# A change to a kernel

A Trainium2 kernel in raw Bass. Each change is traced through the code before it is run; then its result is given, and at the end why.

## The inputs

From the reference program:

~~~python
kernel_name = 'mk_gnn_resnorm_d2_gnn_r8_c708e9'
~~~

The reference program's inputs, by name, type and shape:

~~~text
x: float32 [12500, 128]
src: int32 [200000]
dst: int32 [200000]
edge_attr3_1x32: float32 [200000, 1, 32]
edge_type_5: int32 [200000]
edge_weight1: float32 [200000, 1]
L0_gnn_w1: float32 [640, 128]
L0_gnn_b1: float32 [640]
L0_gnn_g1: float32 [128]
L0_gnn_be1: float32 [128]
L0_gnn_w2: float32 [640, 128]
L0_gnn_b2: float32 [640]
L0_gnn_g2: float32 [128]
L0_gnn_be2: float32 [128]
L1_gnn_W_in: float32 [128, 128]
L1_gnn_Wf1: float32 [32, 128]
L1_gnn_bf1: float32 [128]
L1_gnn_Wf2: float32 [128, 128]
L1_gnn_bf2: float32 [128]
L1_gnn_Wo1: float32 [128, 128]
L1_gnn_bo1: float32 [128]
L1_gnn_Wo2: float32 [128, 128]
L1_gnn_bo2: float32 [128]
~~~

## The kernel

This version passes the check below. Parts that the changes do not touch are left out, as marked.

~~~python
import numpy as np
import concourse.bass as bass
from concourse import mybir
from contextlib import ExitStack
N, E, D, T, RBF = 12500, 200000, 128, 5, 32
EPS = 1e-5
P = 128
TD = T * D
WINDOW = 128
GROUP_TILES = 4
GROUP_EDGES = GROUP_TILES * P
HALF_TILES = 2 * GROUP_TILES
ITER_TILES = 2 * HALF_TILES
COLS_HALF = HALF_TILES * P
ITERS = -(-E // (ITER_TILES * P))
HALVES = 2 * ITERS + 2
TILES = ITERS * ITER_TILES
GATHER_SLOTS = 4
PAIRS = ITERS // 2
COLS = TILES + GATHER_SLOTS * HALF_TILES
GROUPS = TILES // GROUP_TILES
RANGE_PARTS = GROUPS // GROUP_TILES
BLOCKS = -(-N // P)
NPAD = BLOCKS * P
WIDE = 512
# ... lines 26 to 31 left out
SLOTS = 6
OUT_SLOTS = 8
TRANS_ITERS = BLOCKS // SLOTS
LOOP4Y = (CHUNKS - 1) // 4
HIGH = BLOCKS
# ... lines 37 to 40 left out
FIRST_ITERS = 56
GROUPS_IN = [FIRST_ITERS * GROUP_TILES, GROUPS - FIRST_ITERS * GROUP_TILES]
STEPS_IN = [g + BLOCKS - 1 for g in GROUPS_IN]
# ... lines 44 to 49 stand in the diff
STEP_COLS = STEPS + 7
FAR = 1.0e6
EXP_LN_SET = 6
assert ITERS % 2 == 0 and FIRST_ITERS % 2 == 0 and CHUNK_ITERS % 2 == 0
assert X_COLS * X_PARTS == N and X_COLS % BN_CHUNK == 0 and GROUPS % 4 == 0
assert FIRST_STEPS >= STEPS_IN[0] and FIRST_STEPS <= WIDE and HOT <= WIDE and 4 * LOOP4Y == CHUNKS - 1
def gnn_program(nc, dram, out):
    f32, bf16, i32, i16 = mybir.dt.float32, mybir.dt.bfloat16, mybir.dt.int32, mybir.dt.int16
    ALU, ACT, AX = mybir.AluOpType, mybir.ActivationFunctionType, mybir.AxisListType
    ds = bass.ds
    ctx = ExitStack()
    with ctx:
        def sb(name, shape, dt=f32):
            return ctx.enter_context(nc.sbuf_tensor(name, shape, dt))
        def pb(name, shape):
            return ctx.enter_context(nc.psum_tensor(name, shape, f32))
        def sem(name):
# ... lines 67 to 72 stand in the diff
        base_dram = nc.dram_tensor("group_base", (RANGE_PARTS, 4), i32).ap()
        span_dram = nc.dram_tensor("group_span", (RANGE_PARTS, 4), i32).ap()
        buf_x = sb("buf_x", [P, NBUF])
        buf_a = sb("buf_a", [P, NBUF])
        src_idx = sb("src_idx", [P, COLS], i32)
        msg_idx = sb("msg_idx", [P, COLS], i32)
        dst_local = sb("dst_local", [P, COLS])
        cutoff = sb("cutoff", [P, COLS])
        base_row = sb("base_row", [1, GROUPS + 4], i32)
        base_bc = sb("base_bc", [P, GROUPS], i32)
        span_bc = sb("span_bc", [P, GROUPS], i32)
        flag_f = sb("flag_f", [P, 1])
        flag_i = sb("flag_i", [P, 1], i32)
        idx_stage = sb("idx_stage", [P, GATHER_SLOTS, HALF_TILES], i32)
        edge_rows = sb("edge_rows", [P, 2 * HALF_TILES * ROW])
        onehot = sb("onehot", [P, 2, HALF_TILES, WINDOW])
        work = sb("work", [P, 10 * WIDE])
        x_onehot = sb("x_onehot", [P, GROUP_TILES, WIDE])
        x_rem = sb("x_rem", [P, GROUP_TILES])
# ... lines 92 to 97 stand in the diff
        b_types = [sb(f"b_types_{i}", [P, TD]) for i in range(2)]
        gamma = [sb(f"gamma_{i}", [P, 1]) for i in range(2)]
# ... lines 100 to 133 left out
        gathered = [[c.rearrange("p (t n) -> p t n", t=HALF_TILES) for c in (
# ... lines 135 to 138 left out
        out_rows = work[:, 0:SLOTS * TD].rearrange("p (q n) -> p q n", q=SLOTS)
# ... lines 140 to 161 left out
        step_group = dst_local[0:1, STEP_COLS:2 * STEP_COLS].bitcast(i32)
        step_column = src_high[0:1, 0:2 * STEP_COLS].bitcast(i32)
        x1_in = buf_a[:, 12 * WIDE:16 * WIDE].rearrange("p (q n) -> p q n", q=4)
        dst_groups = buf_a[0:RANGE_PARTS, 0:4 * GROUP_EDGES].bitcast(i32).rearrange("p (g n) -> p g n", g=4)
        dst_short = buf_a[0:RANGE_PARTS, 4 * GROUP_EDGES:6 * GROUP_EDGES].bitcast(i16)
        dst_tiles = onehot[:, :, :, :].rearrange("p h t n -> p (h t n)")[:, 0:COLS].bitcast(i32)
        src_split = onehot[:, :, :, :].rearrange("p h t n -> p (h t n)")[:, 0:COLS].bitcast(i32)
        type_tiles = edge_rows[:, 0:COLS].bitcast(i32)
        block_counts = [x_onehot[:, i, 0:HOT] for i in range(2)]
        block_ends, end_column = x_onehot[:, 2, 0:HOT], x_onehot[:, 3, 0:HIGH]
        step_reached = x_onehot[:, 3, HIGH:HIGH + (STEPS + 2) // 2].bitcast(bf16)
        iota_i = x_onehot[:, 0, :].bitcast(i32)
        range_f = x_onehot[0:RANGE_PARTS, 1, 0:8].rearrange("p (a g) -> p a g", a=2)
# ... lines 175 to 180 stand in the diff
        ps_z = [ps_a[0][:, j * WIDE:(j + 1) * WIDE] for j in range(2)]
        ps_w = [ps_a[1][:, j * WIDE:(j + 1) * WIDE] for j in range(2)]
# ... lines 183 to 193 left out
        s_range_in, s_edges_in, s_const_in = sem("range_in"), sem("edges_in"), sem("const_in")
        s_x_in = [sem(f"x_in_{i}") for i in range(X_PARTS)]
        s_iota, s_setup = sem("iota_made"), sem("setup_step")
        s_short, s_short_out = sem("rows_shortened"), sem("short_rows_out")
        s_range_out, s_range_back = sem("range_stored"), sem("range_back")
        s_parts_in, s_bias_split = sem("bias_rows_in"), sem("bias_split")
        s_bn, s_bn_sd = [sem(f"bn_step_{i}") for i in range(2)], [sem(f"bn_sd_{i}") for i in range(2)]
# ... lines 201 to 207 stand in the diff
        s_gather = [[sem(f"gathered_{h}_{j}") for j in range(2)] for h in range(GATHER_SLOTS)]
# ... lines 209 to 217 left out
        s_hout = sem("h_rows_out")
# ... lines 219 to 225 left out
        s_x1out, s_x1_in = sem("x1_out"), [sem(f"x1_in_{q}") for q in range(4)]
# ... lines 227 to 235 left out
        s_scat = [[sem(f"scattered_{h}_{j}") for j in range(2)] for h in range(2)]
# ... lines 237 to 242 left out
        s_fin, s_fin_out = [sem(f"final_ready_{i}") for i in range(2)], [sem(f"final_out_{q}") for q in range(OUT_SLOTS)]
        block = ctx.enter_context(nc.Block())
# ... lines 245 to 250 stand in the diff
            for i in range(X_PARTS):
                part = slice(i * X_COLS, (i + 1) * X_COLS if i < X_PARTS - 1 else NPAD)
# ... lines 253 to 257 left out
            sp.dma_start(wf1[0:RBF, :], dram["Wf1"]).then_inc(s_const_in, 16)
# ... lines 259 to 280 stand in the diff
            def load_ends(h, half):
                sp.dma_start(dst_bc[:, h, :], dst_flat[0:1, ds(half * COLS_HALF, COLS_HALF)].broadcast_to([P, COLS_HALF])
# ... lines 283 to 289 stand in the diff
                sp.wait_ge(s_hrow, m + (1 + SLOT2))
                sp.dma_start(htable[ds(m * WIDE, WIDE), :].rearrange("(b p) n -> p b n", p=P),
                             h_rows.rearrange("p (b n) -> p b n", b=4)).then_inc(s_hout, 16)
                sp.wait_ge(s_x1, m + (1 + SLOT2))
                sp.dma_start(x1_rows[ds(m * P, P), :], x1_stage).then_inc(s_x1out, 16)
            load_x(0)
# ... lines 296 to 301 stand in the diff
                store_chunk(m)
# ... lines 303 to 305 left out
            def load_bases(r):
                return nc.values_load_multi_w_load_instructions(
                    base_row[0:1, ds(r * 4, 4)], engines=[mybir.EngineType.SP], min_val=0, max_val=N - WINDOW,
                    skip_runtime_bounds_check_because="computed as a minimum with N - WINDOW")[1]
            bases = load_bases(0)
            flag = nc.sync.value_load(flag_i[0:1, 0:1], min_val=0, max_val=1)
# ... lines 312 to 314 left out
            def last_chunk():
                store_chunk(CHUNKS_IN)
                sp.wait_ge(s_hout, 16 * CHUNKS + 16)
                sp.wait_ge(s_x1out, 16 * CHUNKS + 16)
            def load_steps(k, j, n, used):
                groups = nc.values_load_multi_w_load_instructions(
                    step_group[0:1, ds(k, 4)], engines=[mybir.EngineType.SP], min_val=0,
                    max_val=(GROUPS - 1) * GROUP_EDGES, skip_runtime_bounds_check_because="computed from the sorted places")[1]
# ... lines 323 to 328 left out
            def refill(beyond):
# ... lines 330 to 351 left out
                for h in range(2):
                    for j in range(2):
                        sp.wait_ge(s_scat[h][j], 64 * FIRST_ITERS)
# ... lines 355 to 360 left out
            with sp.Else():
                sp.wait_ge(s_hout, 16 * CHUNKS_IN + 16)
# ... lines 363 to 365 left out
            for h in range(2):
                sp.wait_ge(s_f_in[h], 16 * (ITERS + 1))
                sp.wait_ge(s_edge_in[h], 16 * (ITERS + 1))
                sp.wait_ge(s_win_in[h], 32 * (ITERS + 1))
            for h in range(2):
                for j in range(2):
                    sp.wait_ge(s_scat[h][j], 64 * ITERS)
# ... lines 373 to 389 left out
            def store_rows(m, q, count):
                sp.wait_ge(s_fin[q % 2], count)
                sp.dma_start(out[ds(m * WIDE, WIDE), :].rearrange("(b p) n -> p b n", p=P),
                             final_rows[:, q, :].rearrange("p (b n) -> p b n", b=4)).then_inc(s_fin_out[q], 16)
# ... lines 394 to 402 left out
            for q in range(OUT_SLOTS):
                sp.wait_ge(s_fin_out[q], 16 * (len(range(q, CHUNKS, OUT_SLOTS)) + 1))
        @block.gpsimd
        def _(pool):
            nc.gpsimd.iota(iota_i, [[1, WIDE]], base=0, channel_multiplier=0).then_inc(s_iota, 1)
            nc.gpsimd.iota(part_i[:, :], [[0, 1]], base=0, channel_multiplier=1).then_inc(s_iota, 1)
# ... lines 409 to 423 stand in the diff
            nc.gpsimd.tensor_tensor(dst_groups, dst_groups,
# ... lines 425 to 439 left out
            for rnd in range(2):
                if rnd == 1:
# ... lines 442 to 448 stand in the diff
                    pool.wait_ge(s_tagged, r * 2 + (h + 1))
                    for j in range(2):
                        pool.wait_ge(s_msg, r * 4 + (2 * h + j + 1 + SLOT2))
                        pool.sem_inc(s_go, 1)
                        for t in range(j * GROUP_TILES, (j + 1) * GROUP_TILES):
                            nc.gpsimd.indirect_dma_start(
                                sorted_rows, bass.IndirectOffsetOnAxis(ap=idx_stage[:, h, t:t + 1], axis=0),
                                msg_rows[:, h, t, :], None,
                            ).then_inc(s_scat[h][j], 16)
            with pool.Fori(0, ITERS) as r:
                scatter_rows(r)
        @block.scalar
        def _(act):
            for rnd in range(2):
# ... lines 463 to 470 left out
                with act.Fori(0, TRANS_ITERS) as r:
                    for j in range(SLOTS):
# ... lines 473 to 478 stand in the diff
                for b in range(4):
# ... lines 480 to 524 left out
            def copy_y(m, s):
                act.wait_ge(s_fo, m + (1 + SLOT2))
                act.sem_inc(s_turn_act, 1)
# ... lines 528 to 540 left out
            def normalise(m, q, stored):
                act.wait_ge(s_fin_out[q], stored)
                act.sem_inc(s_turn_act, 1)
# ... lines 544 to 555 left out
        def _(dve):
            chain_sem, chain_at = None, 0
            def begin_chain(s, at=0):
                nonlocal chain_sem, chain_at
                chain_sem, chain_at = s, at
            def link(ins):
                nonlocal chain_at
                chain_at += 1
                ins.then_inc(chain_sem, 1)
                dve.wait_ge(chain_sem, chain_at)
# ... lines 566 to 569 left out
            link(nc.vector.tensor_scalar(range_i[:, 0, :], range_f[:, 0, :], float(N - WINDOW), None, ALU.min))
# ... lines 571 to 573 left out
            link(nc.vector.tensor_scalar(limits[:, 0:1], limits[:, 2:3], float(WIDE), float(-WIDE * (CHUNK_ITERS - 1)),
                                         ALU.mult, ALU.add))
            link(nc.vector.tensor_scalar(limits[:, 1:2], limits[:, 2:3], float(N), float(CHUNKS_IN * WIDE - WINDOW),
                                         ALU.mult, ALU.add))
            link(nc.vector.tensor_scalar(off_f[:, 0, :], range_i[:, 0, :], limits[:, 0:1], float(N), ALU.is_lt, ALU.mult))
            link(nc.vector.tensor_scalar(off_f[:, 1, :], range_i[:, 0, :], limits[:, 1:2], float(N), ALU.is_gt, ALU.mult))
            link(nc.vector.tensor_tensor(off_f[:, 0, :], off_f[:, 0, :], off_f[:, 1, :], ALU.max))
            link(nc.vector.tensor_tensor(range_i[:, 1, :], range_f[:, 1, :], off_f[:, 0, :], ALU.max))
# ... lines 582 to 589 stand in the diff
                dve.wait_ge(s_range_back, 48)
                link(nc.vector.tensor_tensor(dst_local[:, 0:TILES].rearrange("p (g t) -> p g t", t=GROUP_TILES),
                                             dst_tiles[:, 0:TILES].rearrange("p (g t) -> p g t", t=GROUP_TILES),
                                             base_bc[:, :].unsqueeze(2).broadcast_to([P, GROUPS, GROUP_TILES]),
                                             ALU.subtract))
                link(nc.vector.tensor_scalar(src_split, src_idx[:, :], 7, None, ALU.arith_shift_right))
# ... lines 596 to 626 left out
            def batch_norm(rnd):
# ... lines 628 to 636 left out
                link(nc.vector.tensor_tensor(bn_scale[:, :], gamma[rnd][:, :], bn_tmp[:, 1:2], ALU.mult))
                link(nc.vector.tensor_tensor(bn_tmp[:, 1:2], bn_scale[:, :], bn_mv[:, 0:1], ALU.mult))
                link(nc.vector.tensor_tensor(bn_shift[:, :], beta[rnd][:, :], bn_tmp[:, 1:2], ALU.subtract))
# ... lines 640 to 653 stand in the diff
            def build_onehot(p, it, h):
                shape = [P, HALF_TILES, WINDOW]
                nc.vector.tensor_tensor(
                    onehot[:, h, :, :], ps_iota.unsqueeze(1).broadcast_to(shape),
                    dst_local[:, ds(it * ITER_TILES + h * HALF_TILES, HALF_TILES)].unsqueeze(2).broadcast_to(shape),
                    ALU.is_equal).then_inc(s_onehot[p], 1)
            def build_high(p, it, h):
                shape = [P, HALF_TILES, HIGH]
                nc.vector.tensor_tensor(
                    high_hot[:, h, :, :].rearrange("p j (t n) -> p (j t) n", t=GROUP_TILES),
                    ps_iota[:, 0:HIGH].unsqueeze(1).broadcast_to(shape),
                    src_high[:, ds(it * ITER_TILES + h * HALF_TILES, HALF_TILES)].unsqueeze(2).broadcast_to(shape),
                    ALU.is_equal).then_inc(s_hot[p], 1)
            def pick_ranks(k, h, j, i):
                dve.wait_ge(s_ranked, k * 2 + (j + 1))
                dve.wait_ge(s_placed, k * 2 + (j + SLOT2))
                nc.vector.tensor_tensor(picked, ps_places, high_hot[:, h, j, :], ALU.mult).then_inc(s_picked, 1)
                dve.wait_ge(s_passed, k * 2 + (j + SLOT2))
                nc.vector.tensor_tensor(first_place[:, i, :], first_place[:, i, :], ps_total, ALU.add).then_inc(s_passed, 1)
                dve.wait_ge(s_picked, k * 2 + (j + 1))
                dve.wait_ge(s_placed_out, k + 1)
                nc.vector.tensor_reduce(place_stage[:, h, j * GROUP_TILES:(j + 1) * GROUP_TILES],
                                        picked.rearrange("p (t n) -> p t n", t=GROUP_TILES), AX.X,
                                        ALU.add).then_inc(s_placed, 1)
# ... lines 678 to 687 left out
            def first_places():
                begin_chain(s_first, 2)
                by_tile, by_block = "p (t n) -> p n t", "p (n t) -> p n t"
                for i in range(2):
# ... lines 692 to 699 left out
                    end = block_end[:, i:i + 1]
# ... lines 701 to 713 left out
            def step_table():
                begin_chain(s_table)
                dve.wait_ge(s_steps, 2)
                for i in range(2):
                    n, first = (FIRST_STEPS, STEPS_IN[1])[i], i * FIRST_STEPS
                    at, group = window_at[:, first:first + n], step_group[0:1, first:first + n]
# ... lines 720 to 728 left out
            def accumulate(p, acc, r, h, j, bases):
# ... lines 730 to 732 left out
                at = acc[:, ds(bases[2 * h + j], WINDOW)]
                nc.vector.tensor_tensor(at, at, ps_agg[j], ALU.add).then_inc(s_acc[p], 1)
            def beyond_window(p, acc, r, h):
                for j in range(2):
# ... lines 737 to 748 left out
                    with dve.Fori(0, WIDE_STEPS) as b:
# ... lines 750 to 758 left out
                        at = acc[:, ds(b * WIDE, WIDE)]
                        nc.vector.tensor_tensor(at, at, ps_extra[:, :], ALU.add)
                    nc.vector.drain()
            def load_bases(r):
                return nc.values_load_multi_w_load_instructions(
                    base_row[0:1, ds(r * 4, 4)], engines=[mybir.EngineType.DVE], min_val=0, max_val=N - WINDOW,
                    skip_runtime_bounds_check_because="computed as a minimum with N - WINDOW")[1]
            def y_chunk(m):
                dve.wait_ge(s_xt_in, m * 16 + 16)
                chunk = buf_x[:, ds(m * WIDE, WIDE)]
                nc.vector.scalar_tensor_tensor(out=chunk, in0=x_in, scalar=2.0, in1=chunk, op0=ALU.mult,
                                               op1=ALU.add).then_inc(s_y, 1)
# ... lines 771 to 774 left out
            def scale_rows(m):
# ... lines 776 to 781 left out
                dve.wait_ge(s_hout, m * 16 + 16)
                blocks = "p (b n) -> p b n"
                by_row = rstd.unsqueeze(2).broadcast_to([P, 4, D])
                nc.vector.tensor_tensor(h_rows.rearrange(blocks, b=4), ps_hrows.rearrange(blocks, b=4), by_row,
                                        ALU.mult).then_inc(s_hrow, 1)
                dve.wait_ge(s_x1out, m * 16 + 16)
                nc.vector.tensor_tensor(x1_stage.rearrange(blocks, b=4), ps_xrows.rearrange(blocks, b=4), by_row,
                                        ALU.mult).then_inc(s_x1, 1)
# ... lines 790 to 854 left out
            def round_pass(p):
# ... lines 856 to 860 left out
                dve.wait_ge(s_row_ready[p], BLOCKS + SLOT3)
# ... lines 862 to 873 left out
            batch_norm(0)
# ... lines 875 to 881 stand in the diff
            batch_norm(1)
# ... lines 883 to 885 left out
            def soft_half(k):
                for j in range(2):
                    dve.wait_ge(s_act, k * 6 + (6 + j))
                    nc.vector.scalar_tensor_tensor(out=soft[:, j, :], in0=ps_z[j], scalar=0.0,
                                                   in1=log_z[:, j, :], op0=ALU.max, op1=ALU.add).then_inc(s_soft, 1)
# ... lines 891 to 895 left out
            def stage_cutoff(it, h):
                nc.vector.tensor_copy(cut_stage[:, h, :],
                                      cutoff[:, ds(it * ITER_TILES + h * HALF_TILES, HALF_TILES)]).then_inc(s_cut, 1)
            def spread_beyond(r, h):
                with dve.Fori(0, 2) as j:
                    g = r * 4 + 2 * h + j
                    dst = dst_bc[:, h, ds(j * WIDE, WIDE)]
# ... lines 903 to 911 left out
                    with dve.Fori(0, BLOCKS) as b:
# ... lines 913 to 919 left out
                        at = h_edge[:, ds(j, 1), :].rearrange("p o n -> p (o n)")
                        nc.vector.tensor_tensor(at, at, ps_w[0], ALU.add).then_inc(s_xadd, 1)
# ... lines 922 to 930 left out
            def load_columns(k):
                return nc.values_load_multi_w_load_instructions(
                    step_column[0:1, ds(k, 4)], engines=[mybir.EngineType.DVE], min_val=0, max_val=NPAD - P,
                    skip_runtime_bounds_check_because="computed from the sorted places")[1]
            def add_segment(k, q, column, bank):
                dve.wait_ge(s_seg, k + (1 + STEP_SLOTS))
                dve.wait_ge(s_added, k + SLOT2)
                at = buf_x[:, ds(column, P)]
                nc.vector.tensor_tensor(at, at, ps_seg[bank], ALU.add).then_inc(s_added, 1)
            def convolution_step(r, first, beyond, adding=False, last_turn=False):
                for h in range(2):
# ... lines 942 to 965 left out
                    nc.vector.tensor_copy(msg_rows[:, h, :, D],
                                          src_idx[:, ds(r * ITER_TILES + h * HALF_TILES, HALF_TILES)]).then_inc(s_tagged, 1)
# ... lines 968 to 990 left out
            dve.wait_ge(s_placed_out, 2 * ITERS + SLOT2)
# ... lines 992 to 1030 left out
            def out_soft(m, s):
                dve.wait_ge(s_fact, m * 4 + 5)
                nc.vector.tensor_tensor(soft[:, s, :], log_z[:, s, :], relu_z[:, s, :], ALU.add).then_inc(s_fsoft, 1)
# ... lines 1034 to 1058 left out
            def normalise(m, q, stored):
                dve.wait_ge(s_fin_out[q], stored)
                for b in range(4):
                    last = nc.vector.tensor_scalar(final_rows[:, q, b * P:(b + 1) * P], buf_x[:, ds(m * WIDE + b * P, P)],
                                                   ln_mean[:, ds(m * 4 + b, 1)], ln_rstd[:, ds(m * 4 + b, 1)],
                                                   ALU.subtract, ALU.mult)
# ... lines 1065 to 1070 left out
        @block.tensor
        def _(pe):
# ... lines 1073 to 1083 stand in the diff
                pe.sem_inc(s, SLOT2)
            for s in (s_act, s_fact, s_xagg[2], s_xadd):
                pe.sem_inc(s, 1)
            pe.sem_inc(s_seg, STEP_SLOTS)
            pe.wait_ge(s_const_in, 17 * 16)
            def transform(rnd):
# ... lines 1090 to 1096 left out
                with pe.Fori(0, TRANS_ITERS) as r:
                    for j in range(SLOTS):
                        transform_block(r * SLOTS + j, j)
                for n in range(TRANS_ITERS * SLOTS, BLOCKS):
# ... lines 1101 to 1107 left out
            def count_blocks(k, h, i):
                pe.wait_ge(s_hot[0], k + 1)
# ... lines 1110 to 1116 stand in the diff
                    if j and between:
                        between()
# ... lines 1119 to 1125 stand in the diff
                        last = nc.tensor.matmul(ps_agg[j], rows_in_slot[:, j * GROUP_TILES + t, :], onehot[:, h, j * GROUP_TILES + t, :],
                                                start=(t == 0), stop=(t == GROUP_TILES - 1))
                    last.then_inc(s_agg[p], 1)
                if p == 0:
                    count_blocks(r * 2 + h, h, i)
                if beyond:
                    for j in range(2):
                        g = r * 4 + (2 * h + j)
                        with pe.Fori(0, WIDE_STEPS) as b:
                            pe.wait_ge(s_xoh[p], g * WIDE_STEPS + b + 1)
                            for t in range(GROUP_TILES):
                                last = nc.tensor.matmul(ps_extra[:, :], rows_in_slot[:, j * GROUP_TILES + t, :], x_onehot[:, t, :],
                                                        start=(t == 0), stop=(t == GROUP_TILES - 1))
                            last.then_inc(s_xagg[p], 1)
            def mean(m):
                pe.wait_ge(s_y, m + 1)
                pe.wait_ge(s_yc, m + SLOT2)
                nc.tensor.matmul(ps_mean, ones_d[:, :], buf_x[:, ds(m * WIDE, WIDE)], start=True, stop=True
                                 ).then_inc(s_mean, 1)
            def rows(m):
                pe.wait_ge(s_yc, m + (1 + SLOT2))
                pe.wait_ge(s_hrow, m + SLOT2)
                pe.wait_ge(s_x1, m + SLOT2)
                for b in range(4):
                    tile = slice(b * P, (b + 1) * P)
                    nc.tensor.matmul(ps_hrows[:, tile], centred[:, tile], w_in[:, :], start=True, stop=True)
# ... lines 1152 to 1188 stand in the diff
                    pe.wait_ge(s_first, 20)
                with pe.If(flag > 0):
# ... lines 1191 to 1199 left out
            mean(CHUNKS_IN)
# ... lines 1201 to 1215 left out
            def convolution_step(r, beyond, adding):
                for h in range(2):
# ... lines 1218 to 1246 left out
                    for j in range(2):
                        pe.wait_ge(s_soft, k * 2 + (j + 1 + SLOT2))
                        pe.wait_ge(s_msg, k * 2 + (j - 1 + SLOT2))
                        if beyond:
                            pe.wait_ge(s_xadd, (k * 2 + 2) * BLOCKS + 1)
# ... lines 1252 to 1275 left out
            pe.wait_ge(s_hcopy, 4 * ITERS + SLOT2)
# ... lines 1277 to 1306 left out
def kernel(**inputs):
    import concourse.bacc as bacc
    from concourse.bass_utils import run_bass_kernel_spmd
# ... lines 1310 to 1321 stand in the diff
        "first_w": np.array([[3.0 ** (P // 2 - p), 2 * 3.0 ** (P // 2 - p)] for p in range(P)], np.float32),
        "attr": np.ascontiguousarray(attr.reshape(HALVES, 2, GROUP_EDGES, RBF).transpose(0, 1, 3, 2)
                                     ).reshape(HALVES * 2 * RBF, GROUP_EDGES),
    }
    for i in (1, 2):
        arrays[f"w{i}T"] = np.ascontiguousarray(np.asarray(inputs[f"L0_gnn_w{i}"]).T)
        arrays[f"b{i}"] = np.asarray(inputs[f"L0_gnn_b{i}"]).reshape(1, TD)
        arrays[f"g{i}"] = np.asarray(inputs[f"L0_gnn_g{i}"]).reshape(D, 1)
        arrays[f"be{i}"] = np.asarray(inputs[f"L0_gnn_be{i}"]).reshape(D, 1)
    for name in ("W_in", "Wf1", "Wf2", "Wo1", "Wo2"):
        arrays[name] = np.asarray(inputs[f"L1_gnn_{name}"])
# ... lines 1333 to 1341 left out
~~~

## The check

Each version is built for the chip and then run in the instruction-level simulator with its race detector on. The run must end, and the outputs must be finite and agree with the reference within bounds. A version can fail by a data race, a semaphore race, a deadlock, NaN or inf, wrong values, a read of memory that it has not written, or a refusal by the build. The simulator fills memory that was never written with NaN and refuses most reads of bytes that still belong to an earlier tile.

## Change 1, to the kernel above

~~~diff
--- before.py
+++ after.py
@@ -44,6 +44,10 @@
 BESIDE = ITERS - FIRST_ITERS - 1
 CHUNKS_IN = CHUNKS - 1
 CHUNK_ITERS = ITERS - CHUNKS_IN
+PARTS = ((0, FIRST_ITERS), (FIRST_ITERS, ITERS))
+HELPED = [PAIRS, CHUNK_ITERS // 2]
+HELP_ROWS = P // 2
+HELP_TILE = HALF_TILES - 1
 FIRST_STEPS = BESIDE * STEP_SLOTS
 STEPS = FIRST_STEPS + STEPS_IN[1]
 STEP_LOOPS = (STEPS_IN[1] - 2) // STEP_SLOTS
@@ -67,6 +71,7 @@
             return ctx.enter_context(nc.semaphore(name))
         table = [nc.dram_tensor(f"messages_{i}", (NPAD, TD), f32).ap() for i in range(2)]
         htable = nc.dram_tensor("h_in", (NBUF, D), f32).ap()
+        help_rows = nc.dram_tensor("help_rows", (PAIRS + 1, P), i32).ap()
         x1_rows = nc.dram_tensor("x1_rows", (CHUNKS * P, WIDE), f32).ap()
         sorted_rows = nc.dram_tensor("sorted_rows", (TILES * P, ROW), f32).ap()
         dst_rows = nc.dram_tensor("dst_rows", (RANGE_PARTS + 1, 4 * GROUP_EDGES), i16).ap()
@@ -92,6 +97,7 @@
         h_stage = sb("h_stage", [P, 2, P])
         ones_d = sb("ones_d", [P, P])
         iota_f = sb("iota_f", [P, WIDE])
+        help_idx = [sb(f"help_idx_{e}", [1, HELP_ROWS], i32) for e in range(2)]
         part_i = sb("part_i", [P, 1], i32)
         part_f = sb("part_f", [P, 1])
         w_types = [sb(f"w_types_{i}", [P, TD]) for i in range(2)]
@@ -175,6 +181,7 @@
         range_i = x_onehot[0:RANGE_PARTS, 1, 8:16].bitcast(i32).rearrange("p (a g) -> p a g", a=2)
         off_f = x_onehot[0:RANGE_PARTS, 1, 16:24].rearrange("p (a g) -> p a g", a=2)
         limits = x_onehot[0:RANGE_PARTS, 1, 24:27]
+        help_src, help_type, help_made = (x_onehot[0:PAIRS + 1, 2, i * P:(i + 1) * P].bitcast(i32) for i in range(3))
         banks = pb("banks", [P, 8 * WIDE])
         ps_a = [banks[:, 2 * i * WIDE:2 * (i + 1) * WIDE] for i in range(3)]
         ps_b = [banks[:, (4 + i) * WIDE:(5 + i) * WIDE] for i in range(4)]
@@ -201,7 +208,11 @@
         s_h_ready = [sem(f"h_ready_{i}") for i in range(2)]
         s_mm_done = [sem(f"transform_done_{i}") for i in range(2)]
         s_row_ready = [sem(f"rows_ready_{i}") for i in range(2)]
-        s_row_out = [[sem(f"rows_out_{i}_{q}") for q in range(SLOTS)] for i in range(2)]
+        s_row_out = [sem(f"rows_out_{q}") for q in range(SLOTS)]
+        row_stores = [16 * len(range(q, BLOCKS, SLOTS)) for q in range(SLOTS)]
+        s_help_out = sem("help_rows_out")
+        s_help_idx = [sem(f"help_idx_in_{e}") for e in range(2)]
+        s_help = [[[sem(f"help_rows_in_{p}_{i}_{e}") for e in range(2)] for i in range(2)] for p in range(2)]
         s_clear = [sem(f"acc_cleared_{i}") for i in range(2)]
         s_turn = [sem(f"gather_turn_{i}") for i in range(2)]
         s_idx = [sem(f"idx_ready_{i}") for i in range(3)]
@@ -245,6 +256,26 @@
         SLOT2 = 2
         SLOT3 = 3
         RANGE_LINKS = 11
+        def load_help_indices(queue, e, pair):
+            queue.dma_start(help_idx[e][:, :], help_rows[ds(pair, 1), e * HELP_ROWS:(e + 1) * HELP_ROWS]
+                            ).then_inc(s_help_idx[e], 16)
+        def gather_by_queue(queue, e, p, engine):
+            for q in range(SLOTS):
+                queue.wait_ge(s_row_out[q], (p + 1) * row_stores[q] + 16)
+            source = table[p].rearrange("n (t d) -> (n t) d", t=T)
+            for i, (first, end) in enumerate(PARTS):
+                with queue.Fori(first // 2, min(end // 2, HELPED[p])) as r:
+                    queue.wait_ge(s_help_idx[e], r * 16 + 16 * (1 + p * HELPED[0]))
+                    queue.wait_ge(s_idx[p], r * GATHER_SLOTS + GATHER_SLOTS)
+                    for n in range(0, HELP_ROWS, 4):
+                        row = nc.values_load_multi_w_load_instructions(
+                            help_idx[e][0:1, n:n + 4], engines=[engine], min_val=0, max_val=NPAD * T - 1,
+                            skip_runtime_bounds_check_because="a row of the table by the ranges of src and etype")[1]
+                        for k in range(4):
+                            at = e * HELP_ROWS + n + k
+                            queue.dma_start(gathered[p][GATHER_SLOTS - 1][at:at + 1, HELP_TILE, :],
+                                            source[ds(row[k], 1), :]).then_inc(s_help[p][i][e], 16)
+                    load_help_indices(queue, e, r + 1)
         @block.sync
         def _(sp):
             sp.dma_start(dst_groups, dram["dst_groups"].rearrange("p (g n) -> p g n", g=4)).then_inc(s_range_in, 16)
@@ -259,22 +290,28 @@
             sp.dma_start(wf1[RBF:RBF + 1, :], dram["bf1"]).then_inc(s_const_in, 16)
             for t, name, n in ((b_types[0], "b1", TD), (b_types[1], "b2", TD)):
                 sp.dma_start(t[:, :], dram[name].broadcast_to([P, n])).then_inc(s_const_in, 16)
-            for t, name in ((type_tiles, "etype"), (src_idx[:, :], "src"), (dst_tiles, "dst"), (cutoff[:, :], "cutoff")):
+            for t, name in ((type_tiles, "etype"), (src_idx[:, :], "src"), (help_type, "help_type"), (help_src, "help_src"),
+                            (dst_tiles, "dst"), (cutoff[:, :], "cutoff")):
                 sp.dma_start(t, dram[name]).then_inc(s_edges_in, 16)
             dst_flat = dst_rows.rearrange("(o p) n -> o (p n)", o=1)
             for rnd in range(2):
                 def store_messages(n, q):
                     sp.wait_ge(s_row_ready[rnd], n + (1 + SLOT3))
-                    sp.dma_start(table[rnd][ds(n * P, P), :], out_rows[:, q, :]).then_inc(s_row_out[rnd][q], 16)
+                    sp.dma_start(table[rnd][ds(n * P, P), :], out_rows[:, q, :]).then_inc(s_row_out[q], 16)
                 with sp.Fori(0, TRANS_ITERS) as r:
                     for q in range(SLOTS):
                         store_messages(r * SLOTS + q, q)
                 for n in range(TRANS_ITERS * SLOTS, BLOCKS):
                     store_messages(n, n % SLOTS)
                 if rnd == 0:
+                    sp.wait_ge(s_setup, RANGE_LINKS + 3)
+                    sp.dma_start(help_rows, help_made).then_inc(s_help_out, 16)
+                    sp.wait_ge(s_help_out, 16)
+                    load_help_indices(sp, 0, 0)
                     sp.wait_ge(s_bias_split, 5)
                     for i in range(3):
                         sp.dma_start(bias_rows[i:i + 1, :, :], bias_parts[0:1, i, :, :]).then_inc(s_parts_in, 16)
+                    gather_by_queue(sp, 0, 0, mybir.EngineType.SP)
             def load_attributes(h, half):
                 sp.dma_start(f_sb[0:RBF, h, :, :], dram["attr"][ds(half * (2 * RBF), 2 * RBF), :]
                              .rearrange("(j r) n -> r j n", j=2)).then_inc(s_f_in[h], 16)
@@ -283,7 +320,7 @@
                              ).then_inc(s_edge_in[h], 16)
             sp.wait_ge(s_short_out, 32)
             for q in range(SLOTS):
-                sp.wait_ge(s_row_out[1][q], 16 * (len(range(q, BLOCKS, SLOTS)) + 1))
+                sp.wait_ge(s_row_out[q], 2 * row_stores[q] + 16)
             def load_x(m):
                 sp.dma_start(x_in, dram["xT"][:, ds(m * WIDE, WIDE)]).then_inc(s_xt_in, 16)
             def store_chunk(m):
@@ -296,6 +333,7 @@
             for h in range(2):
                 load_attributes(h, h)
                 load_ends(h, h)
+            gather_by_queue(sp, 0, 1, mybir.EngineType.SP)
             with sp.Fori(0, CHUNKS_IN) as m:
                 sp.wait_ge(s_y, m + 1)
                 load_x(m + 1)
@@ -409,15 +447,18 @@
             def gather_pass(p, source, last_wait):
                 for s, v in last_wait:
                     pool.wait_ge(s, v)
-                with pool.Fori(0, ITERS // 2) as r:
-                    for h in range(GATHER_SLOTS):
-                        pool.wait_ge(s_idx[p], r * GATHER_SLOTS + (h + 1))
-                        pool.sem_inc(s_turn[p], 1)
-                        for t in range(HALF_TILES):
-                            nc.gpsimd.indirect_dma_start(
-                                gathered[p][h][:, t, :], None, source,
-                                bass.IndirectOffsetOnAxis(ap=idx_stage[:, h, t:t + 1], axis=0),
-                            ).then_inc(s_gather[h][t // GROUP_TILES], 16)
+                for first, end, helped in ((0, HELPED[p], True), (HELPED[p], PAIRS, False)):
+                    if first < end:
+                        with pool.Fori(first, end) as r:
+                            for h in range(GATHER_SLOTS):
+                                pool.wait_ge(s_idx[p], r * GATHER_SLOTS + (h + 1))
+                                pool.sem_inc(s_turn[p], 1)
+                                by_queues = helped and h == GATHER_SLOTS - 1
+                                for t in range(HELP_TILE if by_queues else HALF_TILES):
+                                    nc.gpsimd.indirect_dma_start(
+                                        gathered[p][h][:, t, :], None, source,
+                                        bass.IndirectOffsetOnAxis(ap=idx_stage[:, h, t:t + 1], axis=0),
+                                    ).then_inc(s_gather[h][t // GROUP_TILES], 16)
             pool.wait_ge(s_setup, RANGE_LINKS)
             nc.gpsimd.dma_start(base_dram, range_i[:, 0, :]).then_inc(s_range_out, 16)
             nc.gpsimd.dma_start(span_dram, range_i[:, 1, :]).then_inc(s_range_out, 16)
@@ -442,7 +483,7 @@
                     pool.wait_ge(s_closed, 2)
                     nc.gpsimd.memset(buf_x[:, :], 0.0).then_inc(s_clear[1], 1)
                 gather_pass(rnd, table[rnd].rearrange("n (t d) -> (n t) d", t=T),
-                            [(s_row_out[rnd][q], 16 * (len(range(q, BLOCKS, SLOTS)) + 1)) for q in range(SLOTS)])
+                            [(s_row_out[q], (rnd + 1) * row_stores[q] + 16) for q in range(SLOTS)])
             def scatter_rows(r):
                 for h in range(2):
                     pool.wait_ge(s_idx[2], r * 2 + (h + 1))
@@ -473,6 +514,10 @@
                         normalised(r * SLOTS + j, j)
                 for n in range(TRANS_ITERS * SLOTS, BLOCKS):
                     normalised(n, n)
+                if rnd == 0:
+                    act.wait_ge(s_help_out, 16)
+                    load_help_indices(act, 1, 0)
+                gather_by_queue(act, 1, rnd, mybir.EngineType.Activation)
             def deviation(m):
                 act.wait_ge(s_rows, m + (1 + SLOT2))
                 act.wait_ge(s_sd, m + SLOT2)
@@ -582,8 +627,10 @@
             link(nc.vector.memset(eps_col[:, :], EPS))
             def set_up():
                 begin_chain(s_setup, RANGE_LINKS + 1)
-                dve.wait_ge(s_edges_in, 64)
+                dve.wait_ge(s_edges_in, 96)
                 link(nc.vector.scalar_tensor_tensor(out=msg_idx[:, :], in0=src_idx[:, :], scalar=float(T), in1=type_tiles,
+                                                    op0=ALU.mult, op1=ALU.add))
+                link(nc.vector.scalar_tensor_tensor(out=help_made, in0=help_src, scalar=float(T), in1=help_type,
                                                     op0=ALU.mult, op1=ALU.add))
                 for h in range(GATHER_SLOTS):
                     stage_indices(0, h, h)
@@ -640,14 +687,14 @@
             def message_rows(rnd):
                 def add_bias(n, q, stored):
                     dve.wait_ge(s_mm_done[rnd], n + (1 + SLOT2))
-                    dve.wait_ge(s_row_out[rnd][q], stored)
+                    dve.wait_ge(s_row_out[q], stored)
                     nc.vector.tensor_tensor(out_rows[:, q, :], ps_a[q % 3][:, 0:TD], b_types[rnd][:, :],
                                             ALU.add).then_inc(s_row_ready[rnd], 1)
                 with dve.Fori(0, TRANS_ITERS) as r:
                     for q in range(SLOTS):
-                        add_bias(r * SLOTS + q, q, r * 16 + 16)
+                        add_bias(r * SLOTS + q, q, r * 16 + (rnd * row_stores[q] + 16))
                 for n in range(TRANS_ITERS * SLOTS, BLOCKS):
-                    add_bias(n, n % SLOTS, 16 * (n // SLOTS + 1))
+                    add_bias(n, n % SLOTS, 16 * (n // SLOTS + 1) + rnd * row_stores[n % SLOTS])
             def stage_indices(p, half, slot):
                 rows = msg_idx if p < 2 else places
                 nc.vector.tensor_copy(idx_stage[:, slot, :], rows[:, ds(half * HALF_TILES, HALF_TILES)]).then_inc(s_idx[p], 1)
@@ -875,7 +922,7 @@
             message_rows(0)
             flag = set_up()
             for q in range(SLOTS):
-                dve.wait_ge(s_row_out[0][q], 16 * (len(range(q, BLOCKS, SLOTS)) + 1))
+                dve.wait_ge(s_row_out[q], row_stores[q] + 16)
             round_pass(0)
             dve.wait_ge(s_acc[0], GROUPS + SLOT2)
             node_stats(1, buf_a, CHUNKS_IN)
@@ -1073,11 +1120,9 @@
             for rnd in range(2):
                 pe.sem_inc(s_mm_done[rnd], SLOT2)
                 pe.sem_inc(s_row_ready[rnd], SLOT3)
-                for q in range(SLOTS):
-                    pe.sem_inc(s_row_out[rnd][q], 16)
             for p in range(2):
                 pe.sem_inc(s_acc[p], SLOT2)
-            for s in [s_hout, s_x1out] + s_fin_out:
+            for s in [s_hout, s_x1out] + s_row_out + s_fin_out:
                 pe.sem_inc(s, 16)
             for s in (s_yc, s_sd, s_rsd, s_rows, s_x1, s_hrow, s_soft, s_fsoft, s_msg, s_hcopy,
                       s_fz, s_fo, s_fy, s_added, s_count, s_passed, s_placed, s_placed_out):
@@ -1110,7 +1155,7 @@
                 for j in range(2):
                     last = nc.tensor.matmul(ps_counts[i], ones_b[:, :], high_hot[:, h, j, :], start=False, stop=False)
                 last.then_inc(s_count, 1)
-            def aggregate(p, r2, u, h, i, beyond, between=None):
+            def aggregate(p, r2, u, h, i, helped, beyond, between=None):
                 r = r2 * 2 + u
                 rows_in_slot = gathered[p][2 * u + h]
                 for j in range(2):
@@ -1119,7 +1164,15 @@
                     g = r * 4 + (2 * h + j)
                     if p == 1:
                         rank_edges(r * 2 + h, h, j, i)
-                    pe.wait_ge(s_gather[2 * u + h][j], r2 * (16 * GROUP_TILES) + 16 * GROUP_TILES * (1 + p * PAIRS))
+                    tiles = 16 * GROUP_TILES
+                    if 2 * (2 * u + h) + j < 2 * GATHER_SLOTS - 1:
+                        pe.wait_ge(s_gather[2 * u + h][j], r2 * tiles + tiles * (1 + p * PAIRS))
+                    elif helped:
+                        pe.wait_ge(s_gather[2 * u + h][j], r2 * (tiles - 16) + (tiles - 16) * (1 + p * PAIRS))
+                        for e in range(2):
+                            pe.wait_ge(s_help[p][i][e], r2 * (16 * HELP_ROWS) + 16 * HELP_ROWS * (1 - PARTS[i][0] // 2))
+                    else:
+                        pe.wait_ge(s_gather[2 * u + h][j], r2 * tiles + (tiles * (1 + PAIRS) - 16 * (PAIRS + HELPED[1])))
                     pe.wait_ge(s_onehot[p], r * 2 + (h + 1))
                     pe.wait_ge(s_acc[p], g + 1)
                     for t in range(GROUP_TILES):
@@ -1152,37 +1205,38 @@
                     last = nc.tensor.matmul(ps_xrows[:, tile], centred[:, tile], ident[:, :], start=True, stop=True)
                 last.then_inc(s_rows, 1)
             def count_round(beyond):
-                for i, (first, end) in enumerate(((0, FIRST_ITERS), (FIRST_ITERS, ITERS))):
+                for i, (first, end) in enumerate(PARTS):
                     pe.wait_ge(s_hot[0], 1)
                     nc.tensor.matmul(ps_counts[i], ident[:, :], first_place[:, i, :], start=True, stop=False)
                     with pe.Fori(first // 2, end // 2) as r2:
                         for u in range(2):
                             for h in range(2):
-                                aggregate(0, r2, u, h, i, beyond)
+                                aggregate(0, r2, u, h, i, True, beyond)
                     nc.tensor.matmul(ps_counts[i], ident[:, :], first_place[:, i, :], start=False, stop=True
                                      ).then_inc(s_closed, 1)
-            def rank_loop(first, end, i, beyond):
+            def rank_loop(first, end, i, helped, beyond):
                 with pe.Fori(first // 2, end // 2) as r2:
                     for u in range(2):
                         for h in range(2):
-                            aggregate(1, r2, u, h, i, beyond)
+                            aggregate(1, r2, u, h, i, helped, beyond)
             def rank_beyond():
-                rank_loop(0, FIRST_ITERS, 0, True)
-                rank_loop(FIRST_ITERS, ITERS, 1, True)
+                rank_loop(0, FIRST_ITERS, 0, True, True)
+                rank_loop(FIRST_ITERS, CHUNK_ITERS, 1, True, True)
+                rank_loop(CHUNK_ITERS, ITERS, 1, False, True)
                 with pe.Fori(0, CHUNKS_IN) as m:
                     mean(m)
                     rows(m)
             def rank_round():
-                rank_loop(0, FIRST_ITERS, 0, False)
-                rank_loop(FIRST_ITERS, CHUNK_ITERS, 1, False)
+                rank_loop(0, FIRST_ITERS, 0, True, False)
+                rank_loop(FIRST_ITERS, CHUNK_ITERS, 1, True, False)
                 with pe.Fori(CHUNK_ITERS // 2, PAIRS) as r2:
                     for u in range(2):
-                        aggregate(1, r2, u, 0, 1, False, lambda: mean(r2 * 2 + (u - CHUNK_ITERS)))
-                        aggregate(1, r2, u, 1, 1, False, lambda: rows(r2 * 2 + (u - CHUNK_ITERS)))
+                        aggregate(1, r2, u, 0, 1, False, False, lambda: mean(r2 * 2 + (u - CHUNK_ITERS)))
+                        aggregate(1, r2, u, 1, 1, False, False, lambda: rows(r2 * 2 + (u - CHUNK_ITERS)))
             for rnd in range(2):
                 transform(rnd)
                 if rnd == 0:
-                    pe.wait_ge(s_setup, RANGE_LINKS + 21)
+                    pe.wait_ge(s_setup, RANGE_LINKS + 22)
                     pe.wait_ge(s_parts_in, 48)
                     flag = nc.tensor.value_load(flag_i[0:1, 0:1], min_val=0, max_val=1)
                 else:
@@ -1310,12 +1364,16 @@
     def tiles(name, padding=0):
         a = np.asarray(inputs[name]).reshape(E)
         return np.ascontiguousarray(np.pad(a, (0, COLS * P - E), constant_values=padding).reshape(COLS, P).T)
+    def helped(name):
+        a = tiles(name, NPAD - 1 if name == "src" else 0)[:, 0:TILES].T.reshape(PAIRS, TILES // PAIRS, P)[:, -1, :]
+        return np.ascontiguousarray(np.concatenate([a, a[0:1]]))
     x = np.pad(np.asarray(inputs["x"]), ((0, NBUF - N), (0, 0)))
     dst = np.asarray(inputs["dst"])
     attr = np.pad(np.asarray(inputs["edge_attr3_1x32"]).reshape(E, RBF), ((0, HALVES * 2 * GROUP_EDGES - E), (0, 0)))
     arrays = {
         "xT": np.ascontiguousarray(x.T),
         "src": tiles("src", NPAD - 1), "dst": tiles("dst"), "etype": tiles("edge_type_5"), "cutoff": tiles("edge_weight1"),
+        "help_src": helped("src"), "help_type": helped("edge_type_5"),
         "dst_groups": np.pad(dst, (0, GROUPS * GROUP_EDGES - E), mode="edge").reshape(RANGE_PARTS, 4 * GROUP_EDGES),
         "src_groups": np.pad(np.asarray(inputs["src"]), (0, GROUPS * GROUP_EDGES - E), constant_values=NPAD - 1
                              ).reshape(RANGE_PARTS, 4 * GROUP_EDGES),
~~~

### Trace

1. The hunks, in order.
- Constants: PARTS, HELPED, HELP_ROWS, HELP_TILE.
- DRAM scratch `help_rows` (PAIRS + 1, P).
- SBUF `help_idx[0..1]`, [1, 64] i32.
- Views `help_src`, `help_type`, `help_made` in x_onehot plane 2.
- Semaphores: `s_row_out` goes from 12 to 6; `s_help_out`, two `s_help_idx` and eight `s_help` are new.
- `gather_by_queue`, called on SP and ACT, writes tile 7 of gather slot 3.
- SP: two more input loads, the `help_rows` store, first index load, two gather calls.
- Pool: slot 3 gathers 7 tiles while helped.
- ACT: index load and a gather call per round.
- DVE: edges wait 96, one more link, shifted `s_row_out` waits.
- PE: preset of `s_row_out`, new `aggregate` waits, setup wait 22.
- Host: `help_src` and `help_type` arrays.

2. Numbers. ITERS = ceil(200000/2048) = 98, PAIRS = 49, TILES = 1568, BLOCKS = 98, NPAD = 12544. CHUNKS is not printed; 12500/512 suggests 25, so CHUNKS_IN = 24, CHUNK_ITERS = 74, HELPED = [49, 37]. In pairs, PARTS is (0, 28) and (28, 49). The p=1 queue loops are (0, 28) and (28, 37).

3. Does the host pick the right tile? `helped` takes 1568 tiles as (49, 32, 128) and keeps index 31 of each pair. Slot 3, tile 7 is 3*8 + 7 = 31. The destination partition is `e * HELP_ROWS + n + k`, that is 0..63 for SP and 64..127 for ACT, the edge's own partition. Index 12543*5 + 4 = 62719 is the last table row. The values stay below 2^24, where the Trainium skill's vector page says fp32 arithmetic is exact. Source and destination are each one row of 128 floats. Indexing closes.

4. Who writes `help_idx` before it is read? Links start at 12; `msg_idx` makes 13 and `help_made` 14. SP waits `RANGE_LINKS + 3` = 14 before the `help_rows` store, then waits `s_help_out` 16 before loading; ACT waits the same. DVE waits 96 = 6*16 on `s_edges_in`, so both inputs have landed. PE's 21 becomes 22 for the extra link. Waits on `s_setup` or `s_edges_in` in lines left out cannot be checked.

5. Index counts: initial load gives 16; trip r waits `r*16 + 16*(1 + p*49)`. p=0: r=0 waits 16, r=28 waits 464, r=48 waits 784 = 49*16, then loads row 49. Row 49 copies row 0 (`a[0:1]`), which p=1 r=0 needs: wait 800 = 50 loads. p=1 r=36 waits 1376 = 86 loads, and its trailing load takes row 37, which exists and is never used. Only one load per e is outstanding. The overwrite of `help_idx` is issued on the sequencer that loaded the registers, after those loads whose values the row DMAs use. The counts close.

6. Could x_onehot plane 2 be overwritten while `help_made` is being stored? The beyond path writes all four planes from DVE, and slot 0's aggregate does not wait for `s_help`. But PE waits `s_parts_in` 48 before round 0, and SP issues those parts only after `sp.wait_ge(s_help_out, 16)`. An x_onehot write that follows `s_agg` is therefore ordered. Earlier uses printed are planes 0 and 1; the body of `set_up` after `src_split` is left out.

7. `s_row_out`: 17 stores for q = 0, 1 (272) and 16 for the others (256), plus one preset 16. Round 0 trip r waits `r*16 + 16`, and n=96 waits 272, meaning the 16 earlier stores of q=0. Full is 288. Round 1 trip 0 waits 272 + 16 = 288, n=96 waits 16*17 + 272 = 544, and full is 560 = 2*272 + 16. SP, ACT, Pool and DVE use matching full values. Can a round 1 increment arrive before a round 0 waiter has passed? Round 1 messages follow `batch_norm(1)`, after DVE has all round 0 accumulations; these need Pool's gathers and both queues' rows, each after its wait. No.

8. `s_gather` for slot 3, j=1: three tiles per helped pair, 48. p=0 r2=0 waits 48 and r2=48 waits 2352. p=1 r2=36 waits 36*48 + 48*50 = 4128 = 86*48. Unhelped r2=37 waits 37*64 + 64*50 - 16*86 = 4192 = 4128 + 64; r2=48 waits 4896 = 4128 + 12*64. The other seven half slots keep 64 per pair, and Pool's j=0 of slot 3 still has four tiles. These agree.

9. `s_help`: 64 rows*16 = 1024 per pair and e. i=0: r2=0 waits 1024, r2=27 waits 28672. i=1: 28*1024 + 1024*(1 - 28) = 1024; p=0 ends at 21504 and p=1 at 9*1024 = 9216. The DMA page of the Trainium skill warns that an intermediate count says nothing about which bytes landed when transfers share a semaphore. Each wait is for the full 64. Could pair r+1's rows fill pair r's count? The queue waits `s_idx[p]` at `r*4 + 4`, exactly Pool's threshold for slot 3. Pool already relies on that count alone to overwrite the slot, since `s_turn` is an increment; the staging order itself is in left-out lines. Nothing weaker is introduced.

10. Memory moved to SP and ACT: do they lack an order Pool had from its own program? At p=1 Pool waits `s_closed` 2 first, and the queues do not. Their `s_row_out` round 1 wait follows `dve.wait_ge(s_acc[0], GROUPS + SLOT2)`, so every round 0 read of the slots is over. `out_rows` in `work` is also done, because all six q are waited on. Which buffer slot 3 uses is left out. From pair 36 to 37 Pool takes back tile 7 after the same staging count.

11. Deadlock in round 0: SP and ACT trip r need staging that follows pair r-1; pair r-1 needs their trip r-1. PE's `s_parts_in` is issued before SP's gather. SP's round 1 stores come after round 0, where they were needed anyway. No cycle.

12. Deadlock in round 1: SP gathers after `load_x(0)` and the end loads, before `with sp.Fori(0, CHUNKS_IN) as m`. PE's `mean` and `rows` start at pair CHUNK_ITERS // 2 = 37, after the helped pairs 0..36. SP is free then. The rank_beyond split has the same boundary and its chunks follow.

13. ACT in round 1: does it owe anything during pairs 0..36? `dve.wait_ge(s_placed_out, k + 1)` in `pick_ranks` needs someone to free `place_stage`. The preset is SLOT2 = 2 and the index advances by 1, so this is a compute increment. Neighbouring `s_picked`, `s_passed` and `s_placed` are DVE's own semaphores and DVE waits on them, which fits `s_placed_out` as well; were ACT the incrementer after its gather, k=2 would stick. The incrementing line is left out. ACT's printed work, `deviation`, follows `s_rows`, from pair 37.

14. Legality: SBUF writes of one partition by plain HWDGE copies from SP and ACT are allowed, without cast. SBUF grows by 512 bytes a partition; semaphores by 5 net. Neither total can be formed.

15. Weighing: all printed counts agree in first, middle and last trips, and the host layout matches. The riskiest new access is the SP/ACT write to slot 3 tile 7, closed by `queue.wait_ge(s_idx[p], r * GATHER_SLOTS + GATHER_SLOTS)` on the producer side and the full `s_help` wait on PE. The residual doubt is in unseen lines, chiefly ACT's duties in round 1 and stale `s_setup` waits. The forecast is a pass.

Verdict before the run: it passes the check (chance of passing: 70 in 100).

### Result

The version failed with a semaphore race.

~~~text
SemaphoreRace: The program ends on core 0 but no engine of the core is ordered after these semaphore increments. Wait for each on core 0 before the program ends (a plain Pool drain also waits for Pool's own DMAs):
  semaphore $133 help_idx_in_0: SP (I-2220) (incremented it to 1392)
  semaphore $134 help_idx_in_1: Activation (I-6001) (incremented it to 1392)
~~~

## Trying a fix

The message names `help_idx_in_0` on SP and `help_idx_in_1` on Activation, each incremented to 1392 with no engine ordered after that. Per queue there is 1 initial load, then 49 trailing loads in round 0 and 37 in round 1: 87 loads, 16 * 87 = 1392. The last wait, at p=1 r=36, is for 1376, or 86 loads. The added line `load_help_indices(queue, e, r + 1)` then issues load 87, whose rows nobody reads or waits for. Round 0's trailing load is covered by the 800 wait of round 1. The repair can supply a wait for 1392 on each queue. Placed after the loops of `gather_by_queue`, one line serves both queues and also closes round 0 at 800. The final `s_help`, `s_help_out` and `s_row_out` counts are already waited for.

~~~diff
--- before.py
+++ after.py
@@ -277,4 +277,5 @@
                                             source[ds(row[k], 1), :]).then_inc(s_help[p][i][e], 16)
                     load_help_indices(queue, e, r + 1)
+            queue.wait_ge(s_help_idx[e], 16 * (1 + p * HELPED[0] + HELPED[p]))
         @block.sync
         def _(sp):
~~~

The new line waits for 16 * 50 = 800 after round 0 and 16 * 87 = 1392 after round 1, exactly the increments issued, so both named semaphores end ordered and neither wait can stick. Each load depends on nothing later, so no deadlock is added, and no space or semaphore is used. The remaining risk is a fault that only a later part of the check reports, such as wrong values; the message lists no other semaphore. Chance of passing: 91 in 100.

The patched version passed the check.

The run confirms that a wait for 1392 on each queue clears the message, and it shows no second fault; the patched version was not run on a chip. The patch cures the fault for the check and keeps every load. Its wait for 800 after round 0 is more than needed, since round 1 waits for it anyway. It gives up the overlap of each round's trailing load with the queue's later work. By the message's rule, a single wait for 1392 anywhere later in each of the SP and Activation programs would also do (not run).

## Why change 1 failed

The rule is the message's: before the program ends, some engine must be ordered after each DMA's semaphore increment, whether or not the data that came with it is read. Before the change neither `s_help_idx` nor the index prefetch existed, and the kernel's older prefetches, such as `s_f_in`, had waits that counted their extra load.

A chip's results would likely not suffer, because what this last load brings is never read. For SP, the later `s_fin_out` stores, on which SP waits, span 128 partitions and so all 16 DMA engines. The Trainium skill's DMA page says their strongly ordered increments land after earlier writes of each engine. For Activation's load this ordering is less directly settled.

On a chip. Only the checker objects to this; by the code and the pages no harm to the result on a chip follows (not run).

The trace in hindsight. Step 5 held the fault in its own numbers. It counted "p=1 r=36 waits 1376 = 86 loads, and its trailing load takes row 37, which exists and is never used", then closed with "The counts close". It took a load that nobody reads for one that needs no wait.

The kernel shows the habit of closing each DMA semaphore: SP ends with `sp.wait_ge(s_fin_out[q], ...)` for every slot, and waits `16 * (ITERS + 1)` on the prefetched `s_f_in` and `s_edge_in`, whose extra load is counted.

Step 9's reading, that the queues wait for the same staging count as Pool, fits the pass of the patched version, which leaves those lines alone.

To carry over. When a loop prefetches for its next trip, count increments issued against the largest value awaited: if the last prefetch is issued, some engine must be ordered after its increment before the program ends, for example by a wait for the full count, even if its data is never read.
